# A change to a kernel

A Trainium2 kernel in raw Bass. Each change is traced through the code before it is run; then its result is given, and at the end why.

## The inputs

From the reference program:

~~~python
kernel_name = 'mk_decoder_postln_d2_seqx_r4_89a94b'
~~~

The reference program's inputs, by name, type and shape:

~~~text
x: float32 [8, 256, 512]
ctx_2048: float32 [8, 256, 512]
L0_attn_w_qkv: float32 [1536, 512]
L0_attn_w_out: float32 [512, 512]
L0_xattn_Wq: float32 [512, 512]
L0_xattn_bq: float32 [512]
L0_xattn_Wkv: float32 [512, 1024]
L0_xattn_bkv: float32 [1024]
L0_xattn_Wp: float32 [512, 512]
L0_xattn_bp: float32 [512]
L0_ffn_W0: float32 [2048, 512]
L0_ffn_bias0: float32 [2048]
L0_ffn_W1: float32 [512, 2048]
L0_ffn_bias1: float32 [512]
L1_attn_W_in: float32 [512, 1024]
L1_attn_conv_w: float32 [512, 512, 4]
L1_attn_conv_b: float32 [512]
L1_attn_W_x: float32 [512, 160]
L1_attn_W_dt: float32 [128, 512]
L1_attn_b_dt: float32 [512]
L1_attn_A_log: float32 [512, 16]
L1_attn_D: float32 [512]
L1_attn_W_out: float32 [512, 512]
L1_xattn_Wq: float32 [512, 512]
L1_xattn_Wg: float32 [512, 512]
L1_xattn_bg: float32 [512]
L1_xattn_Wkv: float32 [1024, 512]
L1_xattn_Wo: float32 [512, 512]
L1_ffn_gate: float32 [8, 512]
L1_ffn_expert_bias: float32 [8]
L1_ffn_w1: float32 [8, 256, 512]
L1_ffn_w2: float32 [8, 512, 256]
L1_ffn_w3: float32 [8, 256, 512]
L1_ffn_shared_w1: float32 [256, 512]
L1_ffn_shared_w2: float32 [512, 256]
L1_ffn_shared_w3: float32 [256, 512]
~~~

## The kernel

This version passes the check below. Parts that the changes do not touch are left out, as marked.

~~~python
from contextlib import ExitStack
import concourse.bass as bass
from concourse import mybir
F32 = mybir.dt.float32
F16 = mybir.dt.float16
BF16 = mybir.dt.bfloat16
I16 = mybir.dt.int16
ALU = mybir.AluOpType
ACT = mybir.ActivationFunctionType
AX = mybir.AxisListType
P = 128
B, S, D = 8, 256, 512
T = B * S
TT = T // P
TB = S // P
KD = D // P
H, HD = 16, 32
HQ = P // HD
EPS = 1e-5
SCALE = 1.0 / float(HD) ** 0.5
# ... lines 21 to 23 left out
ONE = 1
class Chain:
    def __init__(self, eng, sem, per=0, turn=0):
        self.eng, self.sem, self.per, self.turn, self.n = eng, sem, per, turn, 0
    def __call__(self, ins):
        self.n += 1
        ins.then_inc(self.sem, 1)
        self.eng.wait_ge(self.sem, ONE + self.turn * self.per + self.n)
    def end(self):
        assert self.n == self.per, (self.n, self.per)
def normalise(v, chain, y, out, ln, n):
    for t in range(TB):
        ins = v.bn_stats(ln.stats[:, t, :], y[:, t, :])
    chain(ins)
    v.sem_inc(ln.stats_seen, 1)
    for t in range(TB):
        ins = v.bn_aggr(ln.moments[:, t, :], ln.stats[:, t, :])
    chain(ins)
    v.tensor_scalar(ln.shifted[:, :], ln.moments[:, :, 1], EPS, None, ALU.add).then_inc(ln.shifted_ready, 1)
    v.wait_ge(ln.rstd_ready, ONE + n + 1)
    for t in range(TB):
        ins = v.tensor_scalar(out[:, t, :], y[:, t, :], ln.moments[:, t, 0:1], ln.rstd[:, t:t + 1],
                              ALU.subtract, ALU.mult)
    return ins
def inverse_root(g, ln, n):
    g.wait_ge(ln.shifted_ready, ONE + n + 1)
    g.tensor_tensor(ln.rstd[:, :], ln.shifted[:, :], ln.minus_half[:, :], ALU.pow).then_inc(ln.rstd_ready, 1)
# ... lines 51 to 61 left out
def flat(a):
    return a.rearrange("p a b -> p (a b)")
def spread(row, n):
    return row.rearrange("p (o d) -> p o d", o=1).to_broadcast([P, n, row.shape[-1]])
def each(col, n):
    return col.rearrange("p (h o) -> p h o", o=1).to_broadcast([P, col.shape[-1], n])
def transpose_tokens(pe, dst, src, ident):
    for t in range(TB):
        for c in range(KD):
            ins = pe.transpose(dst[:, c, t * P:(t + 1) * P], src[:, t, c * P:(c + 1) * P], ident[:, :])
    return ins
def to_features(pe, dst, w, at, xT, tiles=KD):
    for m in range(tiles):
        for c in range(KD):
            ins = pe.matmul(dst[:, m, :], w[:, c, at + m * P:at + (m + 1) * P], xT[:, c, :],
                            start=(c == 0), stop=(c == KD - 1))
    return ins
def to_tokens(pe, dst, xT, w, at=0, width=D, tiles=KD, first=True, last=True):
    for t in range(TB):
        for c in range(tiles):
            ins = pe.matmul(dst[:, t, :], xT[:, c, t * P:(t + 1) * P], w[:, c, at:at + width],
                            start=(first and c == 0), stop=(last and c == tiles - 1))
    return ins
def as_features(wide):
    return wide[:, :, :].rearrange("p t (a s) -> p (t a) s", s=S)
def inverse_roots(g, ln):
    g.memset(ln.minus_half[:, :], -0.5).then_inc(ln.half_set, 1)
    g.wait_ge(ln.half_set, ONE + 1)
    with g.Fori(0, B) as n:
        inverse_root(g, ln, n)
def stream(sp, load, store):
    load(0, 0)
    with sp.Fori(0, B // 2 - 1) as pair:
        load(pair, 1)
        store(pair, 0)
        load(pair + 1, 0)
        store(pair, 1)
    load(B // 2 - 1, 1)
    store(B // 2 - 1, 0)
    store(B // 2 - 1, 1)
class Phase:
# ... lines 103 to 113 left out
            self.nc.gpsimd.sem_clear(range(nums[0], nums[0] + n))
            nums = nums[n:]
        self.nc.all_engine_barrier()
    def __exit__(self, *a):
        return self.stack.__exit__(*a)
    def sb(self, name, shape, dt=F32):
        return self.stack.enter_context(self.nc.sbuf_tensor(f"{self.name}_{name}", shape, dt))
    def ps(self, name, shape, dt=F32):
        return self.stack.enter_context(self.nc.psum_tensor(f"{self.name}_{name}", shape, dt))
    def sem(self, name, start=ONE):
        self.sems.append(self.stack.enter_context(self.nc.semaphore(f"{self.name}_{name}")))
        if start:
            self.nc.gpsimd.sem_inc(self.sems[-1], start)
        return self.sems[-1]
    def block(self):
        self.nc.all_engine_barrier()
        return self.stack.enter_context(self.nc.Block())
def tokens(dram, b):
    return dram.rearrange("(b t p) d -> p b t d", p=P, t=TB)[:, bass.ds(b, 1), :, :].rearrange("p b t d -> p (b t) d")
def tiled(dram):
    return dram.rearrange("(k p) n -> p k n", p=P)
def over_partitions(dram, n):
    return dram.rearrange("(a n) -> a n", a=1).to_broadcast([P, n])
def self_attention(nc, A, x_in, x_out):
    with Phase(nc, "sa") as p:
        w_qkv = p.sb("w_qkv", [P, KD, 3 * D])
# ... lines 140 to 150 stand in the diff
        top = p.sb("top", [P, HQ, 2])
        neg = [p.sb(f"neg{s}", [P, HQ, 2]) for s in (0, 1)]
        total = p.sb("total", [P, TB, H])
        inv = p.sb("inv", [P, TB, H])
# ... lines 155 to 169 stand in the diff
        v_ps = p.sem("v_ps"); v_sb = p.sem("v_sb")
        sc_ps = p.sem("sc_ps"); sc_read = p.sem("sc_read")
        neg_ready = p.sem("neg_ready"); prob_ready = p.sem("prob_ready")
# ... lines 173 to 357 stand in the diff
                          ALU.add))
    chain(v.tensor_reduce(peak[:, :], heads(raw[:, :, :]), AX.X, ALU.max, apply_absolute_value=True))
    chain(v.tensor_scalar(scale[:, :], peak[:, :], factor / 127.0, 1e-8, ALU.mult, ALU.max))
    chain(v.reciprocal(inverse[:, :], scale[:, :]))
    if factor != 1.0:
        chain(v.tensor_scalar(inverse[:, :], inverse[:, :], factor, None, ALU.mult))
    chain(v.tensor_tensor(heads(raw[:, :, :]), heads(raw[:, :, :]),
                          inverse[:, :].rearrange("p (h o) -> p h o", o=1).to_broadcast([P, TB * H, HD]), ALU.mult))
def cross_projections(nc, A, x_in, keep):
    with Phase(nc, "xp") as p:
        w_q = p.sb("w_q", [P, KD, D])
        w_kv = p.sb("w_kv", [P, KD, 2 * D])
        b_q = p.sb("b_q", [P, D])
        b_k = p.sb("b_k", [P, D])
        b_v = p.sb("b_v", [P, KD])
        x = [p.sb(f"x{s}", [P, TB, D]) for s in (0, 1)]
        cT = [p.sb(f"cT{s}", [P, KD, S]) for s in (0, 1)]
        xT = p.sb("xT", [P, KD, S])
        raw = p.sb("raw", [P, TB, D])
        peak = p.sb("peak", [P, TB * H])
        scale = [p.sb(f"scale{i}", [P, TB * H]) for i in (0, 1)]
        inverse = p.sb("inverse", [P, TB * H])
        k_int = p.sb("k_int", [P, TB, D], BF16)
        k_val = p.sb("k_val", [P, TB, D])
        k_rest = p.sb("k_rest", [P, TB, D])
        k_split = [p.sb(f"k_split{s}", [P, TB, H, 3, HD], BF16) for s in (0, 1)]
# ... lines 384 to 387 left out
        wide = [p.ps(f"wide{s}", [P, TB, D]) for s in range(3)]
        vt_ps = [p.ps(f"vt_ps{s}", [P, TB, D], BF16) for s in (0, 1)]
        consts = p.sem("consts"); w_loaded = p.sem("w_loaded"); kv_loaded = p.sem("kv_loaded")
        x_loaded = [p.sem(f"x_loaded{s}") for s in (0, 1)]
        c_loaded = [p.sem(f"c_loaded{s}") for s in (0, 1)]
        xT_ps = p.sem("xT_ps"); xT_sb = p.sem("xT_sb")
        q_ps = p.sem("q_ps"); q_raw = p.sem("q_raw")
        k_ps = p.sem("k_ps"); k_raw = p.sem("k_raw")
        v_ps = p.sem("v_ps"); v_sb = p.sem("v_sb")
# ... lines 397 to 399 left out
        chain_v = p.sem("chain_v"); chain_g = p.sem("chain_g"); waited = p.sem("waited"); tail = p.sem("tail")
        block = p.block()
        @block.sync
        def _(sp):
            sp.dma_start(keep.ident[:, :], A["ident"]).then_inc(consts, 16)
            sp.dma_start(b_v[:, :], A["L0_xattn_bkv"][D:2 * D].rearrange("(k p) -> p k", p=P),
                         allow_slow_non_contiguous=True).then_inc(consts, 16)
            sp.dma_start(b_q[:, :], over_partitions(A["L0_xattn_bq"], D)).then_inc(consts, 16)
            sp.dma_start(b_k[:, :], over_partitions(A["L0_xattn_bkv"][0:D], D)).then_inc(consts, 16)
            sp.dma_start(w_kv[:, :, :], tiled(A["L0_xattn_Wkv"])).then_inc(kv_loaded, 16)
            sp.dma_start(w_q[:, :, :], tiled(A["L0_xattn_Wq"])).then_inc(w_loaded, 16)
            def load(pair, s):
                n = pair * 2 + s
                sp.wait_ge(xT_ps, ONE + pair * 2)
                sp.dma_start(x[s][:, :, :], tokens(x_in, n)).then_inc(x_loaded[s], 16)
                sp.wait_ge(v_ps, ONE + pair * 2)
                sp.dma_start(cT[s][:, :, :], tiled(A["ctxT"])[:, :, bass.ds(n * S, S)]).then_inc(c_loaded[s], 16)
# ... lines 417 to 421 left out
            stream(sp, load, keep_k)
# ... lines 423 to 425 left out
        def _(pe):
            pe.wait_ge(consts, ONE + 64)
            with pe.Fori(0, B // 2) as pair:
                for s in (0, 1):
                    n = pair * 2 + s
                    pe.wait_ge(x_loaded[s], ONE + pair * 16 + 16)
                    pe.wait_ge(v_sb, ONE + n)
                    for t in range(TB):
                        for c in range(KD):
                            ins = pe.transpose(wide[0][:, :, :].rearrange("p t (a s) -> p (t a) s", s=S)[:, c, t * P:(t + 1) * P],
                                               x[s][:, t, c * P:(c + 1) * P], keep.ident[:, :])
                    ins.then_inc(xT_ps, 1)
# ... lines 438 to 444 left out
                    ins.then_inc(k_ps, 1)
                    pe.wait_ge(xT_sb, ONE + n + 1)
                    pe.wait_ge(w_loaded, ONE + 16)
# ... lines 448 to 452 left out
                    ins.then_inc(q_ps, 1)
# ... lines 454 to 458 left out
                    ins.then_inc(v_ps, 1)
            pe.wait_ge(v_int_ready, ONE + 1)
            for i in range(TT // TB):
                if i >= 2:
                    pe.wait_ge(vt_read, ONE + i - 1)
                for t in range(TB):
                    for m in range(KD):
                        at = (i * TB + t) * P
# ... lines 467 to 470 left out
        def _(act):
            act.wait_ge(consts, ONE + 64)
            act.activation(keep.ident_b[:, :], keep.ident[:, :], ACT.Copy).then_inc(keep.ident_b_ready, 1)
            with act.Fori(0, B) as n:
                act.wait_ge(xT_ps, ONE + n + 1)
                act.wait_ge(q_ps, ONE + n)
                act.activation(xT[:, :, :].rearrange("p k s -> p (k s)"),
                               wide[0][:, :, :].rearrange("p t d -> p (t d)"), ACT.Copy).then_inc(xT_sb, 1)
            for i in range(TT // TB):
                act.wait_ge(vt_ready, ONE + i + 1)
                act.activation(keep.v_int[:, i * TB:(i + 1) * TB, :].rearrange("p t d -> p (t d)"),
                               vt_ps[i % 2][:, :, :].rearrange("p t d -> p (t d)"), ACT.Copy).then_inc(vt_read, 1)
            act.wait_ge(vt_read, ONE + TT // TB)
        @block.vector
        def _(v):
            v.wait_ge(consts, ONE + 64)
            with v.Fori(0, B // 2) as pair:
                for s in (0, 1):
                    n = pair * 2 + s
                    chain = Chain(v, chain_v, 5 + 6 + 1, n)
                    v.wait_ge(k_ps, ONE + n + 1)
# ... lines 492 to 494 left out
                    v.sem_inc(k_raw, 1)
# ... lines 496 to 498 left out
                    v.wait_ge(q_ps, ONE + n + 1)
                    quantise_rows(v, chain, wide[1], b_q[:, :], raw, peak, scale[1], inverse, SCALE)
                    v.sem_inc(q_raw, 1)
# ... lines 502 to 505 left out
                    v.wait_ge(v_ps, ONE + n + 1)
# ... lines 507 to 510 left out
                    ins.then_inc(v_sb, 1)
                    v.wait_ge(v_sb, ONE + n + 1)
                    chain.end()
            end = Chain(v, tail)
# ... lines 515 to 522 left out
        def _(g):
            with g.Fori(0, B // 2) as pair:
                for s in (0, 1):
                    n = pair * 2 + s
                    chain = Chain(g, chain_g, 5, n)
                    part = lambda i: k_split[s][:, :, :, i, :].rearrange("p t h d -> p (t h) d")
# ... lines 529 to 533 left out
                    g.sem_inc(waited, 1)
                    chain(g.tensor_scalar(part(0), heads(k_val), 1.0, None, ALU.mult))
                    chain(g.tensor_tensor(heads(k_rest), heads(k_val), part(0), ALU.subtract))
                    g.sem_inc(waited, 1)
                    chain(g.tensor_scalar(part(1), heads(k_rest), 1.0, None, ALU.mult))
                    chain(g.tensor_tensor(part(2), heads(k_rest), part(1), ALU.subtract))
                    g.sem_inc(k_split_ready, 1)
                    chain.end()
KEYS = 1024
SLOTS = 3
GROUP = 8
GROUPS = TT // GROUP
PREPS = 2 * TT // GROUP
PREP_AT = {2 + 3 * g: g for g in range(PREPS)}
USES = TT * GROUPS + PREPS
class Transposes:
# ... lines 550 to 559 left out
    def copied(self, eng, sems, h, u):
        e = self.by[u % USES]
        eng.wait_ge(sems[e], ONE + h * self.count[e] + sum(self.by[i] == e for i in range(u + 1)))
def cross_heads(nc, keep):
    tr = Transposes()
    with Phase(nc, "xh") as p:
# ... lines 566 to 570 left out
        scale = [p.sb(f"scale{s}", [P, TT]) for s in range(SLOTS)]
        minus = [p.sb(f"minus{s}", [P, TT]) for s in range(SLOTS)]
        prob = [p.sb(f"prob{s}", [P, 2 * KEYS], I16) for s in (0, 1)]
        probT = [p.sb(f"probT{s}", [P, TT, P], BF16) for s in (0, 1)]
        top = p.sb("top", [P, 3])
        low = p.sb("low", [P, 1])
        bias = [p.sb(f"bias{s}", [P, 1]) for s in (0, 1)]
        total = [p.sb(f"total{s}", [P, 2, TT]) for s in range(SLOTS)]
        both = p.sb("both", [P, TT])
        inv = p.sb("inv", [P, TT])
        sc = [p.ps(f"sc{i}", [P, KEYS]) for i in range(SLOTS)]
        tp = p.ps("tp", [P, GROUP * P], BF16)
# ... lines 583 to 587 left out
        rep_ready = p.sem("rep_ready"); head_ready = p.sem("head_ready"); chain_v = p.sem("chain_v"); chain_o = p.sem("chain_o")
# ... lines 589 to 598 left out
        def _(pe):
            def score(s, i):
                t, half = i // 2, i % 2
                for c in range(2):
                    at = half * KEYS + c * D
                    pe.matmul(row(s, i)[:, c * D:(c + 1) * D], qT[s][:, t * P:(t + 1) * P],
                              kT[s][:, at:at + D], start=True, stop=True).then_inc(scores_ready, 1)
# ... lines 606 to 619 left out
            def values(h, s, t, g):
                tr.copied(pe, copied, h, tr.use(t, g))
                for j in range(GROUP):
                    b = g * GROUP + j
                    ins = pe.matmul(o[:, t, :], probT[t % 2][:, b, :], v_head[s][:, b, :],
                                    start=(b == 0), stop=(b == TT - 1))
                if g == GROUPS - 1:
                    ins.then_inc(tile_done, 1)
# ... lines 628 to 665 left out
        def copy_out(eng, tr_out, s, h, t, g):
            u = tr.use(t, g)
            eng.wait_ge(tp_ready, ONE + h * USES + u + 1 + PREPS)
            if t is None:
                dst = (qT if g < PREPS // 2 else kT)[(s + 1) % SLOTS]
                at = (g * GROUP * P) % T
# ... lines 672 to 683 left out
        def _(act):
            copy = lambda out, src: act.activation(out, src, ACT.Copy)
            def exps(h, s, t, half):
                act.activation(prob[t % 2][:, half * KEYS:(half + 1) * KEYS], row(s, 2 * t + half)[:, :],
                               ACT.Exp, bias=bias[t % 2][:, :], scale=scale[s][:, t:t + 1],
                               accum_out=total[s][:, half, t:t + 1]).then_inc(exp_done, 1)
# ... lines 690 to 702 left out
        def _(v):
            copy = lambda out, src: v.tensor_copy(out, src)
            for g in range(PREPS):
                v.wait_ge(tp_ready, ONE + g + 1)
                dst = (qT if g < PREPS // 2 else kT)[0]
                at = (g * GROUP * P) % T
# ... lines 709 to 720 left out
            def maximum(h, s, i):
                scores = row(s, i % (2 * TT))
# ... lines 723 to 787 left out
def cross_output(nc, A, x_in, x_out, keep):
    with Phase(nc, "xo") as p:
# ... lines 790 to 794 left out
        oT = p.sb("oT", [P, KD, S])
        y = p.sb("y", [P, TB, D])
        y_out = [p.sb(f"y_out{s}", [P, TB, D]) for s in (0, 1)]
        ln = Norm(p)
        oT_psum = [p.ps(f"oT_psum{s}", [P, KD, S]) for s in (0, 1)]
        y_psum = [p.ps(f"y_psum{s}", [P, TB, D]) for s in (0, 1)]
        w_loaded = p.sem("w_loaded")
        x_loaded = [p.sem(f"x_loaded{s}") for s in (0, 1)]
        o_loaded = [p.sem(f"o_loaded{s}") for s in (0, 1)]
        stored = [p.sem(f"stored{s}") for s in (0, 1)]
        oT_ps = p.sem("oT_ps"); oT_sb = p.sem("oT_sb"); y_ps = p.sem("y_ps"); y_read = p.sem("y_read")
# ... lines 806 to 808 left out
        def _(sp):
            sp.dma_start(w[:, :, :], tiled(A["L0_xattn_Wp"])).then_inc(w_loaded, 16)
            sp.dma_start(b[:, :], over_partitions(A["L0_xattn_bp"], D)).then_inc(w_loaded, 16)
            def load(pair, s):
                n = pair * 2 + s
                sp.wait_ge(oT_ps, ONE + pair * 2)
                sp.dma_start(o[s][:, :, :].rearrange("p t d -> p (t d)"),
                             keep.o[:, bass.ds(n * TB, TB), :].rearrange("p t d -> p (t d)")).then_inc(o_loaded[s], 16)
                sp.wait_ge(xb_ready, ONE + pair * 2)
                sp.dma_start(x[s][:, :, :], tokens(x_in, n)).then_inc(x_loaded[s], 16)
            def store(pair, s):
                sp.wait_ge(y_done, ONE + pair * 2 + s + 1)
                sp.dma_start(tokens(x_out, pair * 2 + s), y_out[s][:, :, :]).then_inc(stored[s], 16)
# ... lines 822 to 886 left out
        keep.ident = keep.sb("ident", [P, P])
# ... lines 888 to 898 left out
def gelu_ffn(nc, A, x_in, x_out):
# ... lines 900 to 902 left out
    with Phase(nc, "gf") as p:
# ... lines 904 to 909 left out
        ident = p.sb("ident", [P, P])
        x = [p.sb(f"x{s}", [P, TB, D]) for s in (0, 1)]
        xT = p.sb("xT", [P, KD, S], F16)
# ... lines 913 to 915 left out
        y_out = [p.sb(f"y_out{s}", [P, TB, D]) for s in (0, 1)]
        ln = Norm(p)
# ... lines 918 to 921 left out
        consts = p.sem("consts")
        w_loaded = [p.sem(f"w_loaded{i}") for i in (0, 1)]
        top_ready = p.sem("top_ready"); rest_ready = p.sem("rest_ready"); mid_ready = p.sem("mid_ready")
        split = p.sem("split")
        x_loaded = [p.sem(f"x_loaded{s}") for s in (0, 1)]
        x_free = [p.sem(f"x_free{s}") for s in (0, 1)]
        stored = [p.sem(f"stored{s}") for s in (0, 1)]
        xT_ps = p.sem("xT_ps"); xT_sb = p.sem("xT_sb"); hid_ps = p.sem("hid_ps"); hid_sb = p.sem("hid_sb")
        y_ps = p.sem("y_ps"); y_read = p.sem("y_read"); y_done = p.sem("y_done"); chain_v = p.sem("chain_v")
# ... lines 931 to 946 left out
            def load(pair, s):
                sp.wait_ge(x_free[s], ONE + pair)
                sp.dma_start(x[s][:, :, :], tokens(x_in, pair * 2 + s)).then_inc(x_loaded[s], 16)
            def store(pair, s):
                sp.wait_ge(y_done, ONE + pair * 2 + s + 1)
                sp.dma_start(tokens(x_out, pair * 2 + s), y_out[s][:, :, :]).then_inc(stored[s], 16)
# ... lines 953 to 1030 left out
def state_space(nc, A, x_in, x_out):
# ... lines 1032 to 1035 left out
    HALF = N // 2
# ... lines 1037 to 1042 left out
        w_out = p.sb("w_out", [P, KD, D])
        ident = p.sb("ident", [P, P])
# ... lines 1045 to 1049 left out
        xT = [p.sb(f"xT{s}", [P, KD, S]) for s in (0, 1)]
# ... lines 1051 to 1065 left out
        part = [p.sb(f"part{s}", [P, 2, S]) for s in (0, 1)]
        total = p.sb("total", [P, S])
# ... lines 1068 to 1070 left out
        y_out = p.sb("y_out", [P, TB, D])
        ln = Norm(p)
# ... lines 1073 to 1075 left out
        consts = p.sem("consts"); a_ready = p.sem("a_ready"); w_loaded = p.sem("w_loaded")
        conv_loaded = p.sem("conv_loaded"); rest_loaded = p.sem("rest_loaded"); padded = p.sem("padded")
        x_loaded = p.sem("x_loaded"); res_loaded = p.sem("res_loaded"); stored = p.sem("stored")
        xT_ps = p.sem("xT_ps"); xT_sb = p.sem("xT_sb"); xc_ps = p.sem("xc_ps"); xc_sb = p.sem("xc_sb")
# ... lines 1080 to 1087 left out
        chain_y = p.sem("chain_y"); chain_z = p.sem("chain_z")
        block = p.block()
        def steps(eng, step):
            step(-2, 0, False, False, False, True)
            step(-1, 1, False, False, True, True)
            step(0, 0, False, True, True, True)
            with eng.Fori(0, (B - 4) // 2) as pair:
                step(pair * 2 + 1, 1, True, True, True, True)
                step(pair * 2 + 2, 0, True, True, True, True)
            step(B - 3, 1, True, True, True, True)
            step(B - 2, 0, True, True, True, False)
            step(B - 1, 1, True, True, False, False)
            step(B, 0, True, False, False, False)
# ... lines 1101 to 1113 left out
            def step(n, s, has_y, back, has_a, has_b):
                if has_b and not (isinstance(n, int) and n + 3 >= B):
                    sp.wait_ge(xT_ps, ONE + n + 3)
                    sp.dma_start(x[:, :, :], tokens(x_in, n + 3)).then_inc(x_loaded, 16)
                if has_y:
                    sp.wait_ge(y_done, ONE + n - 1)
                    sp.dma_start(y[:, :, :], tokens(x_in, n - 1)).then_inc(res_loaded, 16)
                if has_a:
                    slot = bc_dram[(1 - s):(2 - s), :]
                    sp.wait_ge(dbc_sb, ONE + n + 2)
                    sp.dma_start(slot.rearrange("o (n t) -> (o n) t", t=S), bc[:, :]).then_inc(bc_out, 16)
                if has_y:
                    sp.wait_ge(y_done, ONE + n)
                    sp.dma_start(tokens(x_out, n - 1), y_out[:, :, :]).then_inc(stored, 16)
                if has_a:
                    sp.wait_ge(bc_out, ONE + 16 * (n + 2))
                    sp.wait_ge(drive_ready, ONE + (n + 1) * CHUNKS)
                    sp.dma_start(flat(b_all[:, :, :]), slot[:, 0:N * S].to_broadcast([P, N * S])).then_inc(b_in, 16)
                    sp.wait_ge(weighted, ONE + (n + 1) * CHUNKS)
                    sp.dma_start(flat(c_all[:, :, :]), slot[:, N * S:2 * N * S].to_broadcast([P, N * S])).then_inc(c_in, 16)
# ... lines 1134 to 1377 left out
        ident = p.sb("ident", [P, P])
# ... lines 1379 to 1383 left out
        xT = p.sb("xT", [P, KD, S])
        low = p.sb("low", [P, TB * D])
        k = p.sb("k", [P, TB, D])
        val = p.sb("val", [P, TB, D])
# ... lines 1388 to 1393 left out
        oT = p.sb("oT", [P, KD, S])
        y = p.sb("y", [P, TB, D])
        y_out = [p.sb(f"y_out{s}", [P, TB, D]) for s in (0, 1)]
        ln = Norm(p)
# ... lines 1398 to 1400 left out
        consts = p.sem("consts"); w_loaded = p.sem("w_loaded"); kv_loaded = p.sem("kv_loaded"); ones_set = p.sem("ones_set")
        x_loaded = [p.sem(f"x_loaded{s}") for s in (0, 1)]
        c_loaded = [p.sem(f"c_loaded{s}") for s in (0, 1)]
        x_free = [p.sem(f"x_free{s}") for s in (0, 1)]
        stored = [p.sem(f"stored{s}") for s in (0, 1)]
        xT_ps = p.sem("xT_ps"); xT_sb = p.sem("xT_sb"); k_ps = p.sem("k_ps"); k_sb = p.sem("k_sb")
        v_ps = p.sem("v_ps"); v_sb = p.sem("v_sb"); q_ps = p.sem("q_ps"); q_sb = p.sem("q_sb")
# ... lines 1408 to 1410 left out
        oT_ps = p.sem("oT_ps"); oT_sb = p.sem("oT_sb"); y_ps = p.sem("y_ps"); y_done = p.sem("y_done")
        chain_v = p.sem("chain_v")
# ... lines 1413 to 1422 left out
            def load(pair, s):
                n = pair * 2 + s
                sp.wait_ge(v_ps, ONE + pair * 2)
                sp.dma_start(cT[s][:, :, :], tiled(A["ctxT"])[:, :, bass.ds(n * S, S)]).then_inc(c_loaded[s], 16)
                sp.wait_ge(x_free[s], ONE + pair)
                sp.dma_start(x[s][:, :, :], tokens(x_in, n)).then_inc(x_loaded[s], 16)
            def store(pair, s):
                sp.wait_ge(y_done, ONE + pair * 2 + s + 1)
                sp.dma_start(tokens(x_out, pair * 2 + s), y_out[s][:, :, :]).then_inc(stored[s], 16)
# ... lines 1432 to 1541 left out
def experts(nc, A, x_in, x_out):
    E = 8
# ... lines 1544 to 1553 left out
        bias = p.sb("bias", [P, E])
        order = p.sb("order", [P, E])
        ident = p.sb("ident", [P, P])
        ident_b = p.sb("ident_b", [P, P], BF16)
        x = [p.sb(f"x{s}", [P, TB, D]) for s in (0, 1)]
        xT = p.sb("xT", [P, KD, S])
# ... lines 1560 to 1573 left out
        y_out = [p.sb(f"y_out{s}", [P, TB, D]) for s in (0, 1)]
        ln = Norm(p)
# ... lines 1576 to 1578 left out
        tp = [p.ps(f"tp{i}", [P, KD, S], BF16) for i in (0, 1)]
        consts = p.sem("consts"); ident_ready = p.sem("ident_ready"); s_loaded = p.sem("s_loaded"); e_loaded = p.sem("e_loaded", start=0)
        x_loaded = [p.sem(f"x_loaded{s}") for s in (0, 1)]
        x_free = [p.sem(f"x_free{s}") for s in (0, 1)]
        stored = [p.sem(f"stored{s}") for s in (0, 1)]
        xT_ps = p.sem("xT_ps"); xT_sb = p.sem("xT_sb"); r_ps = p.sem("r_ps"); r_exp = p.sem("r_exp")
        xe_ready = p.sem("xe_ready"); tp_ps = p.sem("tp_ps"); tp_sb = p.sem("tp_sb")
        up_ps = p.sem("up_ps"); act_ready = p.sem("act_ready"); hid_ready = p.sem("hid_ready"); down = p.sem("down")
        y_done = p.sem("y_done"); chain_v = p.sem("chain_v")
# ... lines 1588 to 1597 left out
            def load(pair, s):
                sp.wait_ge(x_free[s], ONE + pair)
                sp.dma_start(x[s][:, :, :], tokens(x_in, pair * 2 + s)).then_inc(x_loaded[s], 16)
            def store(pair, s):
                sp.wait_ge(y_done, ONE + pair * 2 + s + 1)
                sp.dma_start(tokens(x_out, pair * 2 + s), y_out[s][:, :, :]).then_inc(stored[s], 16)
# ... lines 1604 to 1763 left out
    A = {k[3:]: nc.dram_tensor(k, a.shape, mybir.dt.from_np(a.dtype), kind="ExternalInput").ap()
         for k, a in arrays.items()}
# ... lines 1766 to 1769 left out
~~~

## The check

Each version is built for the chip and then run in the instruction-level simulator with its race detector on. The run must end, and the outputs must be finite and agree with the reference within bounds. A version can fail by a data race, a semaphore race, a deadlock, NaN or inf, wrong values, a read of memory that it has not written, or a refusal by the build. The simulator fills memory that was never written with NaN and refuses most reads of bytes that still belong to an earlier tile. The race detector takes semaphore waits and drains, with what follows from them, as order. Queue order serves between TensorE's matmuls and transposes, except in the row-tile case below; on another engine it does not order a compute instruction's write after an earlier compute instruction's read, whatever the distance. It also counts as data races, when nothing orders them, two engines on one PSUM bank and 32-partition quadrant, reads included; two matmuls from different row tiles of one tiling mode into one bank and quadrant; and two Pool instructions in which different Q7 cores both read or both write the same 16 partitions, the cores being counted from each operand's start partition. A wait on an engine's compute instruction covers its earlier compute instructions. Most reads of SBUF or PSUM bytes last written under another tensor's name are refused, padding included.

## Change 1, to the kernel above

~~~diff
--- before.py
+++ after.py
@@ -140,11 +140,11 @@
         w_out = p.sb("w_out", [P, KD, D])
         ident = p.sb("ident", [P, P])
         mask = p.sb("mask", [P, 3, P])
-        x = [p.sb(f"x{s}", [P, TB, D]) for s in (0, 1)]
-        xT = [p.sb(f"xT{s}", [P, KD, S]) for s in (0, 1)]
-        q = p.sb("q", [P, KD, S])
-        k = p.sb("k", [P, KD, S])
-        val = p.sb("val", [P, TB, D])
+        x = p.sb("x", [P, TB, D])
+        xT = p.sb("xT", [P, KD, S])
+        q = [p.sb(f"q{s}", [P, KD, S]) for s in (0, 1)]
+        k = [p.sb(f"k{s}", [P, KD, S]) for s in (0, 1)]
+        val = [p.sb(f"val{s}", [P, TB, D]) for s in (0, 1)]
         masked = p.sb("masked", [P, HQ, 3, P])
         prob = [p.sb(f"prob{s}", [P, HQ, 3, P]) for s in (0, 1)]
         probT = [p.sb(f"probT{s}", [P, HQ, P]) for s in range(3)]
@@ -155,15 +155,14 @@
         o = p.sb("o", [P, TB, D])
         oT = p.sb("oT", [P, KD, S])
         y = p.sb("y", [P, TB, D])
-        y_out = [p.sb(f"y_out{s}", [P, TB, D]) for s in (0, 1)]
+        y_out = p.sb("y_out", [P, TB, D])
         ln = Norm(p)
-        wide = [p.ps(f"wide{s}", [P, TB, D]) for s in (0, 1)]
+        o_psum = p.ps("o_psum", [P, TB, D])
+        wide = p.ps("wide", [P, TB, D])
         sc = p.ps("sc", [P, 3, D])
         tp = p.ps("tp", [P, HQ, P])
         consts = p.sem("consts"); w_loaded = p.sem("w_loaded"); wo_loaded = p.sem("wo_loaded")
-        x_loaded = [p.sem(f"x_loaded{s}") for s in (0, 1)]
-        x_free = [p.sem(f"x_free{s}") for s in (0, 1)]
-        stored = [p.sem(f"stored{s}") for s in (0, 1)]
+        x_loaded = p.sem("x_loaded"); res_loaded = p.sem("res_loaded"); stored = p.sem("stored")
         xT_ps = p.sem("xT_ps"); xT_sb = p.sem("xT_sb")
         q_ps = p.sem("q_ps"); q_sb = p.sem("q_sb")
         k_ps = p.sem("k_ps"); k_sb = p.sem("k_sb")
@@ -173,185 +172,214 @@
         tp_ps = p.sem("tp_ps"); tp_sb = p.sem("tp_sb")
         o_ps = p.sem("o_ps"); o_sb = p.sem("o_sb")
         oT_ps = p.sem("oT_ps"); oT_sb = p.sem("oT_sb")
-        y_ps = p.sem("y_ps"); y_done = p.sem("y_done")
-        chain_v = p.sem("chain_v")
+        y_ps = p.sem("y_ps"); y_read = p.sem("y_read"); y_done = p.sem("y_done")
+        chain_v = p.sem("chain_v"); chain_y = p.sem("chain_y")
         block = p.block()
+        def steps(eng, step, after_first=False):
+            if not after_first:
+                step(-1, 1, False, False, True)
+            step(0, 0, False, True, True)
+            with eng.Fori(0, (B - 4) // 2) as pair:
+                step(pair * 2 + 1, 1, True, True, True)
+                step(pair * 2 + 2, 0, True, True, True)
+            step(B - 3, 1, True, True, True)
+            step(B - 2, 0, True, True, True)
+            step(B - 1, 1, True, True, False)
+            step(B, 0, True, False, False)
         @block.sync
         def _(sp):
             sp.dma_start(ident[:, :], A["ident"]).then_inc(consts, 16)
+            sp.dma_start(x[:, :, :], tokens(x_in, 0)).then_inc(x_loaded, 16)
+            sp.dma_start(w_qkv[:, :, :], tiled(A["w_qkvT"])).then_inc(w_loaded, 16)
             sp.dma_start(mask[:, :, :], A["window_mask"]).then_inc(consts, 16)
-            sp.dma_start(w_qkv[:, :, :], tiled(A["w_qkvT"])).then_inc(w_loaded, 16)
             sp.dma_start(w_out[:, :, :], tiled(A["w_outT"])).then_inc(wo_loaded, 16)
-            def load(pair, s):
-                sp.wait_ge(x_free[s], ONE + pair)
-                sp.dma_start(x[s][:, :, :], tokens(x_in, pair * 2 + s)).then_inc(x_loaded[s], 16)
-            def store(pair, s):
-                sp.wait_ge(y_done, ONE + pair * 2 + s + 1)
-                sp.dma_start(tokens(x_out, pair * 2 + s), y_out[s][:, :, :]).then_inc(stored[s], 16)
-            stream(sp, load, store)
-            for s in (0, 1):
-                sp.wait_ge(stored[s], ONE + 16 * (B // 2))
+            def step(n, s, has_y, back, has_a):
+                if has_y:
+                    sp.wait_ge(y_done, ONE + n - 1)
+                    sp.dma_start(y[:, :, :], tokens(x_in, n - 1)).then_inc(res_loaded, 16)
+                if has_a and not (isinstance(n, int) and n + 2 >= B):
+                    sp.wait_ge(xT_ps, ONE + n + 2)
+                    sp.dma_start(x[:, :, :], tokens(x_in, n + 2)).then_inc(x_loaded, 16)
+                if has_y:
+                    sp.wait_ge(y_done, ONE + n)
+                    sp.dma_start(tokens(x_out, n - 1), y_out[:, :, :]).then_inc(stored, 16)
+            steps(sp, step)
+            sp.wait_ge(stored, ONE + 16 * B)
         @block.gpsimd
         def _(g):
             inverse_roots(g, ln)
         @block.tensor
         def _(pe):
-            pe.wait_ge(consts, ONE + 32)
-            pe.wait_ge(w_loaded, ONE + 16)
-            with pe.Fori(0, B // 2) as pair:
-                for s in (0, 1):
-                    n = pair * 2 + s
-                    pe.wait_ge(x_loaded[s], ONE + pair * 16 + 16)
-                    pe.wait_ge(q_sb, ONE + n)
-                    pe.wait_ge(o_sb, ONE + n)
-                    for t in range(TB):
-                        for c in range(KD):
-                            ins = pe.transpose(wide[0][:, :, :].rearrange("p t (a s) -> p (t a) s", s=S)[:, c, t * P:(t + 1) * P],
-                                               x[s][:, t, c * P:(c + 1) * P], ident[:, :])
-                    ins.then_inc(xT_ps, 1)
-                    pe.wait_ge(xT_sb, ONE + n + 1)
-                    pe.wait_ge(y_done, ONE + n)
-                    for i, (at, ps_ready) in enumerate(((0, q_ps), (D, k_ps))):
-                        dst = wide[1 - i][:, :, :].rearrange("p t (a s) -> p (t a) s", s=S)
-                        for m in range(KD):
-                            for c in range(KD):
-                                ins = pe.matmul(dst[:, m, :], w_qkv[:, c, at + m * P:at + (m + 1) * P],
-                                                xT[s][:, c, :], start=(c == 0), stop=(c == KD - 1))
-                        ins.then_inc(ps_ready, 1)
-                    pe.wait_ge(q_sb, ONE + n + 1)
-                    for t in range(TB):
-                        for c in range(KD):
-                            ins = pe.matmul(wide[1][:, t, :], xT[s][:, c, t * P:(t + 1) * P],
-                                            w_qkv[:, c, 2 * D:3 * D], start=(c == 0), stop=(c == KD - 1))
-                    ins.then_inc(v_ps, 1)
-                    def scores(r):
-                        pe.wait_ge(sc_read, ONE + n * HQ + r)
-                        rows = slice(r * HD, (r + 1) * HD)
+            def step(n, s, has_y, back, has_a):
+                def scores(r):
+                    pe.wait_ge(sc_read, ONE + n * HQ + r)
+                    rows = slice(r * HD, (r + 1) * HD)
+                    for j in range(HQ):
+                        pe.matmul(sc[:, 0, j * P:(j + 1) * P], q[s][rows, j, 0:P], k[s][rows, j, 0:P],
+                                  start=True, stop=True, tile_position=(r * HD, 0))
+                    for j in range(HQ):
+                        ins = pe.matmul(sc[:, 1 + j // 2, (j % 2) * S:(j % 2 + 1) * S], q[s][rows, j, P:S],
+                                        k[s][rows, j, :], start=True, stop=True, tile_position=(r * HD, 0))
+                    ins.then_inc(sc_ps, 1)
+                def values(r):
+                    pe.wait_ge(prob_ready, ONE + n * HQ + r + 1)
+                    for part in range(3):
+                        pe.wait_ge(tp_sb, ONE + (n * HQ + r) * 3 + part)
                         for j in range(HQ):
-                            pe.matmul(sc[:, 0, j * P:(j + 1) * P], q[rows, j, 0:P], k[rows, j, 0:P],
-                                      start=True, stop=True, tile_position=(r * HD, 0))
-                        for j in range(HQ):
-                            ins = pe.matmul(sc[:, 1 + j // 2, (j % 2) * S:(j % 2 + 1) * S], q[rows, j, P:S],
-                                            k[rows, j, :], start=True, stop=True, tile_position=(r * HD, 0))
-                        ins.then_inc(sc_ps, 1)
-                    def values(r):
-                        pe.wait_ge(prob_ready, ONE + n * HQ + r + 1)
-                        for part in range(3):
-                            g = (n * HQ + r) * 3 + part
-                            pe.wait_ge(tp_sb, ONE + g)
-                            for j in range(HQ):
-                                ins = pe.transpose(tp[:, j, :], prob[r % 2][:, j, part, :], ident[:, :])
-                            ins.then_inc(tp_ps, 1)
-                        pe.wait_ge(tp_sb, ONE + (n * HQ + r) * 3 + 3)
-                        for j in range(HQ):
-                            h = j * HQ + r
-                            cols = slice(h * HD, (h + 1) * HD)
-                            pe.matmul(wide[0][:, 0, cols], probT[0][:, j, :], val[:, 0, cols], start=True, stop=True)
-                            pe.matmul(wide[0][:, 1, cols], probT[1][:, j, :], val[:, 0, cols], start=True, stop=False)
-                            ins = pe.matmul(wide[0][:, 1, cols], probT[2][:, j, :], val[:, 1, cols], start=False, stop=True)
-                        ins.then_inc(o_ps, 1)
+                            ins = pe.transpose(tp[:, j, :], prob[r % 2][:, j, part, :], ident[:, :])
+                        ins.then_inc(tp_ps, 1)
+                    pe.wait_ge(tp_sb, ONE + (n * HQ + r) * 3 + 3)
+                    for j in range(HQ):
+                        h = j * HQ + r
+                        cols = slice(h * HD, (h + 1) * HD)
+                        pe.matmul(o_psum[:, 0, cols], probT[0][:, j, :], val[s][:, 0, cols], start=True, stop=True)
+                        pe.matmul(o_psum[:, 1, cols], probT[1][:, j, :], val[s][:, 0, cols], start=True, stop=False)
+                        ins = pe.matmul(o_psum[:, 1, cols], probT[2][:, j, :], val[s][:, 1, cols], start=False, stop=True)
+                    ins.then_inc(o_ps, 1)
+                if back:
                     pe.wait_ge(k_sb, ONE + n + 1)
                     scores(0)
+                if has_y:
+                    pe.wait_ge(o_sb, ONE + n)
+                    pe.wait_ge(v_sb, ONE + (n + 1 if back else n))
+                    transpose_tokens(pe, as_features(wide), o, ident).then_inc(oT_ps, 1)
+                    pe.wait_ge(oT_sb, ONE + n)
+                    to_tokens(pe, wide, oT, w_out).then_inc(y_ps, 1)
+                if back:
+                    scores(1)
                     pe.wait_ge(v_sb, ONE + n + 1)
-                    for r in range(HQ):
-                        if r + 1 < HQ:
-                            scores(r + 1)
-                        values(r)
-                    pe.wait_ge(o_sb, ONE + n + 1)
-                    for t in range(TB):
-                        for c in range(KD):
-                            ins = pe.transpose(wide[1][:, :, :].rearrange("p t (a s) -> p (t a) s", s=S)[:, c, t * P:(t + 1) * P],
-                                               o[:, t, c * P:(c + 1) * P], ident[:, :])
-                    ins.then_inc(oT_ps, 1)
-                    pe.wait_ge(oT_sb, ONE + n + 1)
-                    pe.wait_ge(wo_loaded, ONE + 16)
-                    for t in range(TB):
-                        for c in range(KD):
-                            ins = pe.matmul(wide[1][:, t, :], oT[:, c, t * P:(t + 1) * P], w_out[:, c, :],
-                                            start=(c == 0), stop=(c == KD - 1))
-                    ins.then_inc(y_ps, 1)
+                    values(0)
+                if has_a:
+                    pe.wait_ge(x_loaded, ONE + 16 * (n + 2))
+                    if has_y:
+                        pe.wait_ge(y_read, ONE + n)
+                    elif back:
+                        pe.wait_ge(v_sb, ONE + n + 1)
+                    transpose_tokens(pe, as_features(wide), x, ident).then_inc(xT_ps, 1)
+                if back:
+                    scores(2)
+                if has_a:
+                    pe.wait_ge(xT_sb, ONE + n + 2)
+                    if not back:
+                        pe.wait_ge(w_loaded, ONE + 16)
+                    to_features(pe, as_features(wide), w_qkv, 0, xT).then_inc(q_ps, 1)
+                if back:
+                    values(1)
+                    scores(3)
+                if has_a:
+                    pe.wait_ge(q_sb, ONE + n + 2)
+                    to_features(pe, as_features(wide), w_qkv, D, xT).then_inc(k_ps, 1)
+                if back:
+                    values(2)
+                if has_a:
+                    pe.wait_ge(k_sb, ONE + n + 2)
+                    to_tokens(pe, wide, xT, w_qkv, at=2 * D).then_inc(v_ps, 1)
+                if back:
+                    values(3)
+            pe.wait_ge(consts, ONE + 32)
+            step(-1, 1, False, False, True)
+            pe.wait_ge(wo_loaded, ONE + 16)
+            steps(pe, step, after_first=True)
         @block.scalar
         def _(act):
-            with act.Fori(0, B // 2) as pair:
-                for s in (0, 1):
-                    n = pair * 2 + s
-                    act.wait_ge(xT_ps, ONE + n + 1)
-                    act.activation(xT[s][:, :, :].rearrange("p k s -> p (k s)"),
-                                   wide[0][:, :, :].rearrange("p t d -> p (t d)"), ACT.Copy).then_inc(xT_sb, 1)
-                    act.wait_ge(q_ps, ONE + n + 1)
-                    act.wait_ge(sc_ps, ONE + n * HQ)
-                    act.activation(q[:, :, :].rearrange("p k s -> p (k s)"),
-                                   wide[1][:, :, :].rearrange("p t d -> p (t d)"), ACT.Copy).then_inc(q_sb, 1)
-                    act.wait_ge(k_ps, ONE + n + 1)
-                    act.activation(k[:, :, :].rearrange("p k s -> p (k s)"),
-                                   wide[0][:, :, :].rearrange("p t d -> p (t d)"), ACT.Copy).then_inc(k_sb, 1)
-                    act.wait_ge(v_ps, ONE + n + 1)
-                    act.wait_ge(o_ps, ONE + n * HQ)
-                    act.activation(val[:, :, :].rearrange("p t d -> p (t d)"),
-                                   wide[1][:, :, :].rearrange("p t d -> p (t d)"), ACT.Copy).then_inc(v_sb, 1)
-                    for r in range(HQ):
-                        act.wait_ge(neg_ready, ONE + n * HQ + r + 1)
-                        if r >= 2:
-                            act.wait_ge(tp_ps, ONE + (n * HQ + r - 1) * 3)
-                        else:
-                            act.wait_ge(tp_ps, ONE + n * HQ * 3)
-                        for j in range(HQ):
-                            h = j * HQ + r
-                            act.activation(prob[r % 2][:, j, 0, :], masked[:, j, 0, :], ACT.Exp, scale=SCALE,
-                                           bias=neg[r % 2][:, j, 0:1], accum_out=total[:, 0, h:h + 1])
-                            ins = act.activation(prob[r % 2][:, j, 1:3, :].rearrange("p a b -> p (a b)"),
-                                                 masked[:, j, 1:3, :].rearrange("p a b -> p (a b)"), ACT.Exp,
-                                                 scale=SCALE, bias=neg[r % 2][:, j, 1:2],
-                                                 accum_out=total[:, 1, h:h + 1])
-                        ins.then_inc(prob_ready, 1)
-                    act.wait_ge(oT_ps, ONE + n + 1)
-                    act.activation(oT[:, :, :].rearrange("p k s -> p (k s)"),
-                                   wide[1][:, :, :].rearrange("p t d -> p (t d)"), ACT.Copy).then_inc(oT_sb, 1)
+            def step(n, s, has_y, back, has_a):
+                copy = lambda dst, src: act.activation(flat(dst[:, :, :]), flat(src[:, :, :]), ACT.Copy)
+                def exps(r):
+                    act.wait_ge(neg_ready, ONE + n * HQ + r + 1)
+                    if r >= 2:
+                        act.wait_ge(tp_ps, ONE + (n * HQ + r - 1) * 3)
+                    else:
+                        act.wait_ge(tp_ps, ONE + n * HQ * 3)
+                    for j in range(HQ):
+                        h = j * HQ + r
+                        act.activation(prob[r % 2][:, j, 0, :], masked[:, j, 0, :], ACT.Exp, scale=SCALE,
+                                       bias=neg[r % 2][:, j, 0:1], accum_out=total[:, 0, h:h + 1])
+                        ins = act.activation(prob[r % 2][:, j, 1:3, :].rearrange("p a b -> p (a b)"),
+                                             masked[:, j, 1:3, :].rearrange("p a b -> p (a b)"), ACT.Exp,
+                                             scale=SCALE, bias=neg[r % 2][:, j, 1:2],
+                                             accum_out=total[:, 1, h:h + 1])
+                    ins.then_inc(prob_ready, 1)
+                if has_y:
+                    act.wait_ge(oT_ps, ONE + n)
+                    copy(oT, wide).then_inc(oT_sb, 1)
+                if back:
+                    exps(0)
+                    exps(1)
+                if has_a:
+                    act.wait_ge(xT_ps, ONE + n + 2)
+                    copy(xT, wide).then_inc(xT_sb, 1)
+                if back:
+                    exps(2)
+                if has_a:
+                    act.wait_ge(q_ps, ONE + n + 2)
+                    if has_y:
+                        act.wait_ge(sc_ps, ONE + n * HQ)
+                    copy(q[1 - s], wide).then_inc(q_sb, 1)
+                if back:
+                    exps(3)
+                if has_a:
+                    act.wait_ge(k_ps, ONE + n + 2)
+                    copy(k[1 - s], wide).then_inc(k_sb, 1)
+                    act.wait_ge(v_ps, ONE + n + 2)
+                    if has_y:
+                        act.wait_ge(o_ps, ONE + n * HQ)
+                    copy(val[1 - s], wide).then_inc(v_sb, 1)
+            steps(act, step)
         @block.vector
         def _(v):
             v.wait_ge(consts, ONE + 32)
-            with v.Fori(0, B // 2) as pair:
-                for s in (0, 1):
-                    n = pair * 2 + s
-                    chain = Chain(v, chain_v, 2 * HQ + 2 + 2, n)
-                    def soften(r):
-                        v.wait_ge(sc_ps, ONE + n * HQ + r + 1)
-                        v.wait_ge(prob_ready, ONE + n * HQ + r)
-                        v.tensor_tensor(masked[:, :, 0, :], sc[:, 0, :].rearrange("p (j c) -> p j c", c=P),
-                                        mask[:, 0:1, :].to_broadcast([P, HQ, P]), ALU.add)
-                        chain(v.tensor_tensor(masked[:, :, 1:3, :].rearrange("p j a c -> p j (a c)"),
-                                              sc[:, 1:3, :].rearrange("p b (j c) -> p (b j) c", c=S),
-                                              mask[:, 1:3, :].rearrange("p (o a) c -> p o (a c)", o=1)
-                                              .to_broadcast([P, HQ, S]), ALU.add))
-                        v.sem_inc(sc_read, 1)
-                        v.tensor_reduce(top[:, :, 0], masked[:, :, 0, :], AX.X, ALU.max)
-                        chain(v.tensor_reduce(top[:, :, 1], masked[:, :, 1:3, :].rearrange("p j a c -> p j (a c)"),
-                                              AX.X, ALU.max))
-                        v.tensor_scalar(neg[r % 2][:, :, :], top[:, :, :], -SCALE, None, ALU.mult)\
-                            .then_inc(neg_ready, 1)
-                    def copies(r):
-                        for part in range(3):
-                            v.wait_ge(tp_ps, ONE + (n * HQ + r) * 3 + part + 1)
-                            v.wait_ge(o_ps, ONE + n * HQ + r)
-                            v.tensor_copy(probT[part][:, :, :], tp[:, :, :]).then_inc(tp_sb, 1)
+            def step(n, s, has_y, back, has_a):
+                chain = Chain(v, chain_v, 2 * HQ + 1, n)
+                last = Chain(v, chain_y, 3, n - 1)
+                def soften(r):
+                    v.wait_ge(sc_ps, ONE + n * HQ + r + 1)
+                    v.wait_ge(prob_ready, ONE + n * HQ + r)
+                    v.tensor_tensor(masked[:, :, 0, :], sc[:, 0, :].rearrange("p (j c) -> p j c", c=P),
+                                    mask[:, 0:1, :].to_broadcast([P, HQ, P]), ALU.add)
+                    chain(v.tensor_tensor(masked[:, :, 1:3, :].rearrange("p j a c -> p j (a c)"),
+                                          sc[:, 1:3, :].rearrange("p b (j c) -> p (b j) c", c=S),
+                                          mask[:, 1:3, :].rearrange("p (o a) c -> p o (a c)", o=1)
+                                          .to_broadcast([P, HQ, S]), ALU.add))
+                    v.sem_inc(sc_read, 1)
+                    v.tensor_reduce(top[:, :, 0], masked[:, :, 0, :], AX.X, ALU.max)
+                    chain(v.tensor_reduce(top[:, :, 1], masked[:, :, 1:3, :].rearrange("p j a c -> p j (a c)"),
+                                          AX.X, ALU.max))
+                    v.tensor_scalar(neg[r % 2][:, :, :], top[:, :, :], -SCALE, None, ALU.mult)\
+                        .then_inc(neg_ready, 1)
+                def copies(r):
+                    for part in range(3):
+                        v.wait_ge(tp_ps, ONE + (n * HQ + r) * 3 + part + 1)
+                        v.wait_ge(o_ps, ONE + n * HQ + r)
+                        v.tensor_copy(probT[part][:, :, :], tp[:, :, :]).then_inc(tp_sb, 1)
+                if back:
                     soften(0)
-                    for r in range(HQ):
-                        if r + 1 < HQ:
-                            soften(r + 1)
-                        copies(r)
+                if has_y:
+                    v.wait_ge(y_ps, ONE + n)
+                    v.wait_ge(res_loaded, ONE + 16 * n)
+                    last(v.tensor_tensor(y[:, :, :], wide[:, :, :], y[:, :, :], ALU.add))
+                    v.sem_inc(y_read, 1)
+                if back:
+                    soften(1)
+                    copies(0)
+                if has_y:
+                    v.wait_ge(stored, ONE + 16 * (n - 1))
+                    normalise(v, last, y, y_out, ln, n - 1).then_inc(y_done, 1)
+                    last.end()
+                if back:
+                    soften(2)
+                    copies(1)
+                    soften(3)
+                    copies(2)
+                    copies(3)
                     chain(v.reciprocal(inv[:, :, :], total[:, :, :]))
                     v.wait_ge(o_ps, ONE + (n + 1) * HQ)
                     v.wait_ge(oT_ps, ONE + n)
                     v.tensor_tensor(o[:, :, :].rearrange("p t (h d) -> p (t h) d", d=HD),
-                                    wide[0][:, :, :].rearrange("p t (h d) -> p (t h) d", d=HD),
+                                    o_psum[:, :, :].rearrange("p t (h d) -> p (t h) d", d=HD),
                                     inv[:, :, :].rearrange("p t (h o) -> p (t h) o", o=1)
                                     .to_broadcast([P, TB * H, HD]), ALU.mult).then_inc(o_sb, 1)
-                    v.wait_ge(y_ps, ONE + n + 1)
-                    chain(v.tensor_tensor(y[:, :, :], wide[1][:, :, :], x[s][:, :, :], ALU.add))
-                    v.sem_inc(x_free[s], 1)
-                    v.wait_ge(stored[s], ONE + pair * 16)
-                    normalise(v, chain, y, y_out[s], ln, n).then_inc(y_done, 1)
                     chain.end()
+            steps(v, step)
 def quantise_rows(v, chain, ps, bias, raw, peak, scale, inverse, factor):
     heads = lambda a: a.rearrange("p t (h d) -> p (t h) d", d=HD)
     chain(v.tensor_tensor(raw[:, :, :], ps[:, :, :], bias.rearrange("p (o d) -> p o d", o=1).to_broadcast([P, TB, D]),
~~~

### Trace

1. The hunks, in order.
   - Hunk 1 makes `x` and `xT` single and doubles `q`, `k` and `val`.
   - Hunk 2 makes `y_out` single and replaces `wide[0/1]` by `o_psum` and `wide`. It makes `x_loaded` and `stored` single, drops `x_free` and adds `res_loaded`.
   - Hunk 3 adds `y_read` and `chain_y`, plus the shared `steps`. The sync, tensor, scalar and vector programs become a pipeline: step n finishes output of tile n-1 (`has_y`), attends on tile n (`back`) and projects tile n+1 (`has_a`).

2. Space. In PSUM, `o_psum` takes 2 banks, `wide` 2, `sc` 3 and `tp` 1: exactly 8. In SBUF, `q`, `k` and `val` add 12 KiB, while `x`, `xT` and `y_out` give 12 KiB back, so there is no growth.

3. Trip counts with B=8. The steps run -1, 0, then a loop of (8-4)//2 = 2 trips giving 1,2 and 3,4, then 5, 6, 7, 8. `has_a` covers -1..6, tiles 0..7. `back` covers 0..7. `has_y` covers 1..8, tiles 0..7. Parity: s=1 at -1, s=0 at 0, and s=1 at `pair * 2 + 1`. Tile n+1 goes into `q[1 - s]`, which is the next step's `q[s]`. PE runs step -1 itself and passes `after_first=True`, so nothing is doubled.

4. Chains. `chain` has per = 2*4+1 = 9: four `soften` calls give 8 and the reciprocal 1. `last` has per = 3: the add plus two inside `normalise`, turn n-1. At n=1 it waits ONE+1, +2, +3; at n=8, ONE+22..24. Both match, and `end()` is called only in branches that counted.

5. DMA semaphores. Can two loads of `x` share a count? The load of tile n+2 waits `xT_ps, ONE + n + 2`; that increment follows PE's `x_loaded, ONE + 16 * (n + 2)`, so the previous load is complete and `x` has been read. Step -1 loads tile 1, step 5 tile 7, and step 6 skips. `res_loaded`: the load of tile n-1 waits `y_done, ONE + n - 1`, so tile n-2 has finished with `y` and consumed its load. `stored`: the store of tile n-1 follows `y_done`, whose normalise waited `stored, ONE + 16 * (n - 1)`. The Trainium skill's page on DMA warns that two flights on one semaphore can fill each other's count; on each of `x_loaded`, `res_loaded` and `stored` only one is in flight.

6. Each rewrite of `wide`, middle step n=3.
   - PE first waits `v_sb, ONE + 4`: ACT has read tile 3's values. The transposes of `o` follow. ACT copies them to `oT`, and PE waits `oT_sb, ONE + 3` before `to_tokens`.
   - DVE adds from `wide`, waits on chain_y and increments `y_read` to ONE+3. PE waits for that before transposing `x`.
   - Then `xT_sb`, `q_sb` and `k_sb` at ONE+5 each precede the next overwrite.
   - At n=0 there is no y part, and `elif back` waits `v_sb, ONE + 1`.
   - At n=8, does PE overwrite the output of tile 6 unread, with no `y_read` wait? It waits `o_sb, ONE + 8`, and that DVE instruction was issued after DVE waited for the tile 6 add. Ordered, without a bank collision.

7. `o_psum`. DVE reads it at the end of step n. The next `values(0)` comes after PE's `o_sb, ONE + n` in its own step numbering, hence after the read. Accumulation: each head's `start=True`, then `start=False` in bank 1 complete before the next `start=True`, so bits cleared over the bank, as the skill's PSUM page describes, hurt no open sum.

8. Double buffers. ACT writes `q[1 - s]` after `sc_ps, ONE + n * HQ`, all scores of tile n-1, the former user. `k[1 - s]` follows that same wait. `val[1 - s]` waits `o_ps, ONE + n * HQ`. At n=-1 and 0 both slots are fresh. Single `xT`: ACT overwrites it in step n after having waited `v_ps, ONE + n + 1` in step n-1, the last reader of the old contents.

9. Softmax buffers across steps. `exps(0)` rewrites `prob[0]` after `tp_ps, ONE + n * HQ * 3`, all transposes of tile n-1. `total` is rewritten after `neg_ready`, issued behind the waited reciprocal. `masked`, `top` and `neg` are rewritten after `prob_ready, ONE + n * HQ + r`; ACT got there through `neg_ready`, which closes the read of `top` too. `probT` is rewritten after `o_ps, ONE + n * HQ + r`. The `inv` rewrite in step n+1 needs the former multiply complete: DVE has waited `y_ps, ONE + n + 1`, which PE signals after waiting on `o_sb`.

10. Removed waits around the norm. The last `tensor_scalar` of `normalise` reads `moments` and `rstd`, and no chain covers it. Does the next `bn_aggr` race with it? Before that, DVE waits `stored, ONE + 16 * (n - 1)`; the store was issued after `y_done` of that tile. For n=2: `stored` 16 follows `y_done` ONE+1. The same wait covers `y_out`, and Pool's rewrite of `rstd` follows `shifted_ready` behind it. `o` is rewritten after `oT_ps, ONE + n`; `oT` is rewritten after `oT_ps`, which follows PE's previous `to_tokens`.

11. Deadlock walk, n=3. PE: `scores(0)`, the output of tile 2, `scores(1)`, `values(0)`. DVE: `soften(0)`, add, `soften(1)`, `copies(0)`; ACT: `oT`, `exps(0)`, `exps(1)`. `soften(1)` needs `exps(0)`, which has no later need. The add needs the residual: sync issues it before its `xT_ps` wait, and `y_done` ONE+2 came from step 2. PE's `xT` transposes need tile 4, loaded in sync step 2. `scores(2)` feeds `soften(2)`; `exps(2)` needs `soften(2)` and the `values(0)` transposes. PE waits `q_sb` after `scores(3)`, and ACT's q copy sits before `exps(3)`. `exps(3)` needs `soften(3)`, fed by `scores(3)`, and `values(1)`; `scores(3)` and `values(1)` are both earlier on PE than the `k_sb` wait. `values(2)` needs `copies(2)`, behind `soften(3)`, whose scores are already issued. `values(3)` comes last and needs `exps(3)` and, part by part, `copies(3)`. The normalise needs the tile 1 store, behind the tile 4 `xT_ps` wait in sync step 2 only. No cycle.

12. Ends and operands. Step 8: `v_sb, ONE + 8`, `o_sb, ONE + 8`, `stored, ONE + 112`; sync ends on `stored, ONE + 128` with 8 stores. Constants: PE and DVE wait `consts` 32, PE also `w_loaded` and `wo_loaded`. The residual add takes one PSUM and one SBUF input, legal on DVE. `y` is written by DMA under its own name before the read, exactly tile n-1. `flat` of [P,2,512] and [P,4,256] both give 1024.

13. The riskiest new access is PE's reuse of the only `wide` between tiles, notably at step 8 without a `y_read` wait; `pe.wait_ge(o_sb, ONE + n)` closes it. Next is the norm's uncovered last read, closed by the `stored` wait. No fault stands, so the forecast is that the kernel passes; what remains is mainly risk in unprinted `Norm` and `Phase` lines.

Verdict before the run: it passes the check (chance of passing: 92 in 100).

### Result

The version passed the check.

## Why change 1 passed

A near version deadlocked:

~~~text
DeadlockException: Deadlock detected!
simulate(): machine quiescent with 15 timeline(s) still parked — deadlock:
  Core 0: DVE waits for SP, SP waits for PE, PE waits for DVE.
  The program has branches, so an instruction said to be still to come may never run.
  Core 0: DVE is stuck at I-2177 (TensorTensor, kernel.py:358): sa_res_loaded (Sem108) is 1 and must be >= 17. SP I-129 (DMACopy, kernel.py:202) would add 16, but comes 4 instructions after I-16020, where SP is stuck; 5 more instructions would add to it.
[cut]
~~~

From that version to this one:

~~~diff
--- before.py
+++ after.py
@@ -195,10 +195,11 @@
             sp.dma_start(w_out[:, :, :], tiled(A["w_outT"])).then_inc(wo_loaded, 16)
             def step(n, s, has_y, back, has_a):
+                if has_y:
+                    sp.wait_ge(y_done, ONE + n - 1)
+                    sp.dma_start(y[:, :, :], tokens(x_in, n - 1)).then_inc(res_loaded, 16)
                 if has_a and not (isinstance(n, int) and n + 2 >= B):
                     sp.wait_ge(xT_ps, ONE + n + 2)
                     sp.dma_start(x[:, :, :], tokens(x_in, n + 2)).then_inc(x_loaded, 16)
                 if has_y:
-                    sp.wait_ge(y_done, ONE + n - 1)
-                    sp.dma_start(y[:, :, :], tokens(x_in, n - 1)).then_inc(res_loaded, 16)
                     sp.wait_ge(y_done, ONE + n)
                     sp.dma_start(tokens(x_out, n - 1), y_out[:, :, :]).then_inc(stored, 16)
~~~

The tightest place is the residual load into `y`. PE cannot finish `values(0)` unless DVE runs `copies(0)`, and DVE reaches that only after the add, which waits `res_loaded, ONE + 16 * n`. So sync must issue `sp.dma_start(y[:, :, :], tokens(x_in, n - 1))` before it parks on `sp.wait_ge(xT_ps, ONE + n + 2)`. This version does: the residual load waits only for `y_done, ONE + n - 1`, which at n=1 asks for no finished tile.

In the near version the `xT_ps` wait came first. At n=1 sync wants xT_ps at 4, the increment of PE's step 1. PE puts those transposes after `values(0)` and after `y_read, ONE + n`. DVE waits for 17 on `sa_res_loaded`, which is 1, and the message puts the missing I-129 behind sync's parked I-16020. The printed cycle is DVE, SP, PE. PE's exact wait is cut from the message; likely it is `tp_sb` for part 1 of `values(0)`, since the first copy of that round is behind DVE's add.

The deciding rule comes from the code: each engine's program meets its waits in order, so a load must not stand behind a wait that needs that load. Reuse of the single `wide` holds through `v_sb`, `y_read` and, in step 8, `o_sb`.

On a chip. No chip run of this version is shown, and a pass in the simulator leaves that open.

The trace in hindsight. The forecast was right. Step 11 decided it: "The add needs the residual: sync issues it before its `xT_ps` wait" is exactly the order whose reversal deadlocked the near version. Its walk used n=3, while the near version stopped at n=1, where the same order of waits applies. The result settles for the simulator the doubt about unprinted `Norm` and `Phase` lines that step 13 left open; the trace's last doubt rested on those left-out lines.

To carry over. When a kernel is turned into a software pipeline and one queue issues several loads per step, check for each load that no wait ahead of it on that queue needs work that depends on the load itself, beginning with the first step that has all the parts.
